# A change to a kernel

A Trainium2 kernel in Tile for eight cores. Each change is traced through the code before it is run; then its result is given, and at the end why.

## The inputs

From the reference program:

~~~python
kernel_name = 'mk_seq_postln_d1_jaxref_r4_fd86f1'
_drawn_inputs = setup_float32
def setup_float32(seed: int=0):
    np.random.seed(seed)
    _w = jnp.asarray
    def _L0_attn_setup():
        import math
        import jax, jax.numpy as jnp
        import numpy as np
        N_HEADS = 16
        D_EMBED = 256
        key = jax.random.key(0)
        ks = jax.random.split(key, 5)
        b, l, d = (2, 512, D_EMBED)
        return {'x': jax.random.normal(ks[0], (b, l, d), dtype=jnp.float32), 'w_in': jax.random.normal(ks[1], (3 * d, d), dtype=jnp.float32) * 0.02, 'b_in': jax.random.normal(ks[2], (3 * d,), dtype=jnp.float32) * 0.02, 'w_out': jax.random.normal(ks[3], (d, d), dtype=jnp.float32) * 0.02, 'b_out': jax.random.normal(ks[4], (d,), dtype=jnp.float32) * 0.02}
    _L0_attn_in = _L0_attn_setup()
    def _L0_ffn_setup():
        import jax, jax.numpy as jnp
        import numpy as np
        N_HEAD = 16
        N_ACTIVE = 4
        D_MODEL = 256
        D_ATTN = 64
        B = 4
        S = 512
        key = jax.random.key(0)
        ks = jax.random.split(key, 6)
        sc = 1.0 / np.sqrt(D_MODEL).astype(np.float32)
        return {'x': jax.random.normal(ks[0], (B, S, D_MODEL), jnp.float32), 'Wq': jax.random.normal(ks[1], (D_MODEL, N_HEAD * D_ATTN), jnp.float32) * sc, 'bq': jnp.zeros((N_HEAD * D_ATTN,), jnp.float32), 'Wk': jax.random.normal(ks[2], (D_MODEL, N_HEAD * D_ATTN), jnp.float32) * sc, 'bk': jnp.zeros((N_HEAD * D_ATTN,), jnp.float32), 'Wv': jax.random.normal(ks[3], (D_MODEL, N_HEAD * D_ATTN), jnp.float32) * sc, 'bv': jnp.zeros((N_HEAD * D_ATTN,), jnp.float32), 'Wr': jax.random.normal(ks[4], (D_MODEL, N_HEAD), jnp.float32) * sc, 'br': jnp.zeros((N_HEAD,), jnp.float32), 'Wo': jax.random.normal(ks[5], (N_ACTIVE * D_ATTN, D_MODEL), jnp.float32) * (1.0 / np.sqrt(N_ACTIVE * D_ATTN).astype(np.float32)), 'bo': jnp.zeros((D_MODEL,), jnp.float32)}
    _L0_ffn_in = _L0_ffn_setup()
    _d = {'L0_attn_x': _L0_attn_in['x'], 'L0_attn_w_in': _L0_attn_in['w_in'], 'L0_attn_b_in': _L0_attn_in['b_in'], 'L0_attn_w_out': _L0_attn_in['w_out'], 'L0_attn_b_out': _L0_attn_in['b_out'], 'L0_ffn_Wq': _L0_ffn_in['Wq'], 'L0_ffn_bq': _L0_ffn_in['bq'], 'L0_ffn_Wk': _L0_ffn_in['Wk'], 'L0_ffn_bk': _L0_ffn_in['bk'], 'L0_ffn_Wv': _L0_ffn_in['Wv'], 'L0_ffn_bv': _L0_ffn_in['bv'], 'L0_ffn_Wr': _L0_ffn_in['Wr'], 'L0_ffn_br': _L0_ffn_in['br'], 'L0_ffn_Wo': _L0_ffn_in['Wo'], 'L0_ffn_bo': _L0_ffn_in['bo']}
    _x0 = _d['L0_attn_x']
    _d['L0_attn_x'] = jax.random.normal(jax.random.fold_in(jax.random.key(0), 1), (4, 2048, 256), dtype=_x0.dtype)
    del _x0
    return _d
def setup_float32(seed=0):
    import zlib
    import numpy as np
    out = dict(_drawn_inputs(seed))
    spreads = {'L0_ffn_bq': (0.0, 0.8),
     'L0_ffn_bk': (0.0, 0.8),
     'L0_ffn_bv': (0.0, 0.1),
     'L0_ffn_br': (0.0, 0.1),
     'L0_ffn_bo': (0.0, 0.1)}
    factors = {'L0_attn_b_in': 5.613}
    for name, (base, spread) in spreads.items():
        noise = np.random.default_rng([zlib.crc32(name.encode()), seed]).standard_normal(out[name].shape)
        drawn = base * np.exp(spread * noise) if base else spread * noise
        out[name] = jnp.asarray(drawn.astype(out[name].dtype))
    for name, factor in factors.items():
        out[name] = (out[name] * factor).astype(out[name].dtype)
    return out
def setup_inputs():
    return {k: jnp.asarray(v).astype(jnp.bfloat16) for k, v in setup_float32(0).items()}
~~~

## The kernel

This version passes the check below. Parts that the changes do not touch are left out, as marked.

~~~python
from contextlib import ExitStack
import concourse.bass as bass
from concourse import mybir
from concourse.replica_groups import PhysicalAddress, get_dma_mask_from_physical, logical_to_physical_core_id
BF = mybir.dt.bfloat16
F32 = mybir.dt.float32
I32 = mybir.dt.int32
U32 = mybir.dt.uint32
ALU = mybir.AluOpType
ACT = mybir.ActivationFunctionType
EPS = 1e-5
PIECES = [1, 1, 1, 1, 2, 1, 2]
REC_LO, REC_HI = 1e-30, 1e25
def input_shard_spec():
    return {"L0_attn_x": (("core_a", "core_b"), "hbm", None)}
def kernel(tc, ins, outs):
    nc = tc.nc
    out = outs[0]
    x = ins["L0_attn_x"]
    w_in, b_in = ins["L0_attn_w_in"], ins["L0_attn_b_in"]
    w_out, b_out = ins["L0_attn_w_out"], ins["L0_attn_b_out"]
    Wq, Wk, Wv = ins["L0_ffn_Wq"], ins["L0_ffn_Wk"], ins["L0_ffn_Wv"]
# ... lines 23 to 31 left out
    ):
        xT = [cp.tile([128, 2, 512], BF, name=f"xT{g}") for g in range(2)]
        woutT = cp.tile([128, 2, 256], BF, name="woutT")
        won_sb = cp.tile([128, 2, 256], BF, name="won_sb")
        wv_sb = cp.tile([128, 2, 256], BF, name="wv_sb")
        wk_sb = cp.tile([128, 2, 1024], BF, name="wk_sb")
        wq_sb = cp.tile([128, 2, 1024], BF, name="wq_sb")
        wvv_sb = cp.tile([128, 2, 1024], BF, name="wvv_sb")
        bvi_sb = cp.tile([128, 2], BF, name="bvi_sb")
        boutc_sb = cp.tile([128, 2], BF, name="boutc_sb")
        bout_sb = cp.tile([1, 256], BF, name="bout_sb")
        wr_sb = cp.tile([128, 2, 16], BF, name="wr_sb")
        br_sb = cp.tile([1, 16], BF, name="br_sb")
        bqr_sb = cp.tile([16, 2, 64], BF, name="bqr_sb")
        bv_sb = cp.tile([128, 1024], BF, name="bv_sb")
        bo_sb = cp.tile([128, 256], BF, name="bo_sb")
        wvin = w_in[:, :].rearrange("(c i t d) f -> c i d t f", c=2, i=8, t=3)
        ones_sb = cp.tile([128, 128], BF, name="ones_sb")
        nc.vector.memset(ones_sb[:], 1.0)
        ident = cp.tile([128, 128], BF, name="ident")
        nc.gpsimd.affine_select(out=ident[:], in_=ones_sb[:], pattern=[[-1, 128]],
                                compare_op=ALU.is_equal, fill=0.0, base=0, channel_multiplier=1)
        epsc = cp.tile([128, 1], F32, name="epsc")
        nc.vector.memset(epsc[:], EPS)
        sq = cp.tile([128, 1], F32, name="sq")
# ... lines 57 to 73 left out
        zer = cp.tile([128, 512], BF, name="zer")
        nc.vector.memset(zer[:], 0.0)
        mhalf = cp.tile([128, 4], F32, name="mhalf")
        nc.vector.memset(mhalf[:], -0.5)
        brow = cp.tile([128, 256], BF, name="brow")
        nc.vector.memset(brow[:], 0.0)
        Vo = [cp.tile([128, 2, 4, 65], BF, name=f"Vo{i}") for i in range(4)]
        Vp = [cp.tile([128, 2, 4, 65], BF, name=f"Vp{i}") for i in range(4)]
        QT = [cp.tile([128, 2, 256], BF, name=f"QT{i}") for i in range(4)]
        KTo = [cp.tile([128, 2, 256], BF, name=f"KTo{i}") for i in range(4)]
        KTp = [cp.tile([128, 2, 256], BF, name=f"KTp{i}") for i in range(4)]
        KT, V = KTo + KTp, Vo + Vp
        for i in range(4):
            nc.gpsimd.memset(Vo[i][:, :, :, 64:65], 1.0)
        wc = cp.tile([128, 2, 256], BF, name="wc")
        x1 = cp.tile([128, 8, 256], BF, name="x1")
        x1T = [cp.tile([128, 2, 256], BF, name=f"x1T{u}") for u in range(4)]
        x1b = cp.tile([128, 8, 256], F32, name="x1b")
        lgo = cp.tile([1, 16], F32, name="lgo")
        lga = cp.tile([1, 8, 16], F32, name="lga")
        lg = cp.tile([1, 16], F32, name="lg")
        wrb = cp.tile([128, 32], BF, name="wrb")
        gb = cp.tile([128, 32], BF, name="gb")
        w32 = cp.tile([128, 32], BF, name="w32")
        wrow = cp.tile([128, 16], BF, name="wrow")
        nc.vector.memset(wrow[:], 0.0)
        ltok = cp.tile([128, 144], BF, name="ltok")
        cneg = cp.tile([128, 128], BF, name="cneg")
        nc.vector.memset(cneg[:], -1.0 / 256)
        br32 = cp.tile([1, 16], F32, name="br32")
        v8 = cp.tile([1, 8], F32, name="v8")
        i8 = cp.tile([1, 8], U32, name="i8")
        nc.gpsimd.tensor_scalar(br32[:], br_sb[:], 1024.0, None, ALU.mult)
        blocks = [[0, 1], [2, 3], [4], [5], [6], [7], [7]]
        HALF = {5: 0, 6: 1}
        gats = [cp.tile([64 if i in HALF else 128, 8, len(ts), 256], BF, name=f"gat{i}") for i, ts in enumerate(blocks)]
        sem0 = [3 + sum(PIECES[:i]) for i in range(len(blocks))]
        NS = 3 + sum(PIECES) + 2
        flo = cp.tile([1, 1], F32, name="flo")
        fla = cp.tile([1, 8, 1], F32, name="fla")
        gatS = cp.tile([128, 8, 8, 256], BF, name="gatS")
# ... lines 115 to 117 left out
        with tc.psum_pool(name="ps1", bufs=1) as ps1:
            def warm(n):
                w = ps1.tile([128, 512], F32, name="warm")
                for _ in range(n):
                    nc.tensor.matmul(w[:], lhsT=zer[:, 0:128], rhs=zer[:], start=True, stop=True)
            pm = ps1.tile([128, 512], F32, name="pm")
            if True:
                warm(5)
                pwc = [ps1.tile([128, 256], F32, name=f"pwc{ic}", tag="y", bufs=4) for ic in range(2)]
# ... lines 127 to 136 left out
                def prep0():
                    pr = ps1.tile([128, 512], F32, name="pr", tag="px1", bufs=2)
                    for c in range(2):
                        nc.tensor.matmul(pr[:, c * 16:(c + 1) * 16], lhsT=ident[:], rhs=wr_sb[:, c, :], start=c == 0, stop=False,
                                         skip_group_check=True)
                        for o in range(2):
                            nc.tensor.matmul(pr[:, c * 16:(c + 1) * 16], lhsT=cneg[:], rhs=wr_sb[:, o, :], start=False, stop=o == 1,
                                             skip_group_check=True)
                    nc.vector.tensor_copy(wrb[:], pr[:, 0:32])
                def prep1():
                    pg = ps1.tile([128, 512], F32, name="pg", tag="px1", bufs=2)
                    for c in range(2):
                        for o in range(2):
                            nc.tensor.matmul(pg[:, c * 16:(c + 1) * 16], lhsT=won_sb[:, o, c * 128:(c + 1) * 128],
                                             rhs=wrb[:, o * 16:(o + 1) * 16], start=c == 0 and o == 0, stop=o == 1, skip_group_check=True)
                    return pg
                def prep2():
                    pw = ps1.tile([128, 512], F32, name="pw", tag="px1", bufs=2)
# ... lines 155 to 166 left out
                def prep3():
                    pt = ps1.tile([128, 512], F32, name="pt", tag="px1", bufs=2)
                    nc.tensor.matmul(pt[:, 0:128], lhsT=ones_sb[:], rhs=wrow[:].unsqueeze(1).broadcast_to((128, 8, 16)),
                                     start=True, stop=False, skip_group_check=True)
                    for t in range(8):
                        for c in range(2):
                            nc.tensor.matmul(pt[:, t * 16:(t + 1) * 16], lhsT=xT[t // 4][:, c, t % 4 * 128:(t % 4 + 1) * 128],
                                             rhs=w32[:, c * 16:(c + 1) * 16], start=False, stop=c == 1, skip_group_check=True)
                    nc.tensor.matmul(pt[:, 128:144], lhsT=bqr_sb[:].rearrange("h r d -> h (r d)"), rhs=ident[0:16, 0:16],
                                     start=False, stop=True, skip_group_check=True)
                    return pt
                pb = ps1.tile([1, 512], F32, name="pb", tag="px1", bufs=2)
# ... lines 179 to 181 left out
                mvs = [cp.tile([128, 4, 2], F32, name=f"mv{g}") for g in range(2)]
                sqv = [cp.tile([128, 4], F32, name=f"sqv{g}") for g in range(2)]
                rsb = [cp.tile([128, 4], BF, name=f"rsb{g}") for g in range(2)]
                rstd = [cp.tile([128, 4], F32, name=f"rstd{g}") for g in range(2)]
                nmr = [cp.tile([128, 4], F32, name=f"nmr{g}") for g in range(2)]
                def bns(u, mid=None):
                    st = cp.tile([128, 2, 6], F32, name=f"bst{u}")
                    for j in range(2):
                        nc.vector.bn_stats(st[:, j, :], ys[u][:, j, :])
                        if j == 0 and mid:
                            mid()
                    return st
                def bna(u, st):
                    for j in range(2):
                        nc.vector.bn_aggr(mvs[u // 2][:, u % 2 * 2 + j, :], st[:, j, :])
                def scales(g):
                    nc.scalar.activation(sqv[g][:], mvs[g][:, :, 1], ACT.Ln, bias=epsc[:])
                    nc.scalar.activation(rsb[g][:], sqv[g][:], ACT.Exp, scale=-0.5)
                    nc.scalar.activation(rstd[g][:], sqv[g][:], ACT.Exp, scale=-0.5)
                def shift(g):
                    nc.vector.scalar_tensor_tensor(nmr[g][:], mvs[g][:, :, 0], -1.0, rstd[g][:], ALU.mult, ALU.mult)
                px1s = {}
                def norm(u, j, eng):
                    g, k = u // 2, u % 2 * 2 + j
                    if eng is nc.scalar:
                        eng.activation(x1[:, u * 2 + j, :], ys[u][:, j, :], ACT.Identity, bias=nmr[g][:, k:k + 1], scale=rstd[g][:, k:k + 1])
                    else:
                        eng.tensor_scalar(x1[:, u * 2 + j, :], ys[u][:, j, :], mvs[g][:, k, 0:1], rstd[g][:, k:k + 1], ALU.subtract, ALU.mult)
                def sums(g):
                    for k in range(4):
                        t = g * 4 + k
                        nc.tensor.matmul(pm[0:1, 0:16], lhsT=rsb[g][:, k:k + 1], rhs=ltok[:, t * 16:(t + 1) * 16],
                                         start=t == 0, stop=t == 7)
                def transp(u):
                    t = ps1.tile([128, 2, 256], BF, name="px1", tag="y" if u > 1 else "px1", bufs=4 if u > 1 else 2)
                    px1s[u] = t
                    for j in range(2):
                        for c in range(2):
                            nc.tensor.transpose(t[:, c, j * 128:(j + 1) * 128], x1[:, u * 2 + j, c * 128:(c + 1) * 128], ident[:])
                def evac(u, cpy):
                    cpy(x1T[u][:], px1s[u][:])
                def unit(u):
                    y = ps1.tile([128, 2, 256], F32, name="y", bufs=4)
                    ys.append(y)
                    for j in range(2):
                        o = u % 2 * 256 + j * 128
                        for c in range(2):
                            nc.tensor.matmul(y[:, j, :], lhsT=xT[u // 2][:, c, o:o + 128], rhs=wc[:, c, :],
                                             start=j == 0 and c == 0, stop=False, skip_group_check=True)
                    if u == 0:
                        prep0()
                    nc.tensor.matmul(y[:], lhsT=ones_sb[:], rhs=brow[:].unsqueeze(1).broadcast_to((128, 2, 256)),
                                     start=False, stop=True, skip_group_check=True)
                V_, A_ = nc.vector, nc.scalar
                def bns_act(u):
                    sm = cp.tile([128, 2], F32, name="sm")
                    negm = cp.tile([128, 2], F32, name="negm")
                    sqs = cp.tile([128, 2], F32, name="sqs")
                    for j in range(2):
                        junk = wp.tile([128, 256], BF, name="junk")
                        nc.scalar.activation(junk[:], ys[u][:, j, :], ACT.Identity, accum_out=sm[:, j:j + 1])
                    nc.scalar.activation(negm[:], sm[:], ACT.Copy, scale=-1.0 / 256)
                    for j in range(2):
                        junk = wp.tile([128, 256], BF, name="junk")
                        nc.scalar.activation(junk[:], ys[u][:, j, :], ACT.Square, bias=negm[:, j:j + 1], accum_out=sqs[:, j:j + 1])
                    nc.gpsimd.tensor_scalar(mvs[u // 2][:, u % 2 * 2:u % 2 * 2 + 2, 0], negm[:], -1.0, None, ALU.mult)
                    nc.gpsimd.tensor_scalar(mvs[u // 2][:, u % 2 * 2:u % 2 * 2 + 2, 1], sqs[:], 1.0 / 256, None, ALU.mult)
                unit(0)
                st = {0: bns(0)}
# ... lines 251 to 277 left out
                shift(1)
                nc.vector.tensor_tensor(lgo[:], pm[0:1, 0:16], br32[:], ALU.add)
                nc.vector.memset(bv_sb[0:1, 0:1], 0.0)
                nc.vector.memset(bo_sb[0:1, 0:1], 0.0)
# ... lines 282 to 293 left out
                cc.wait_inc(cc.sems[0], 16, acquire=[lga[:]])
                nc.vector.tensor_tensor(lg[:], lga[:, bass.ds(pair0, 1), :], lga[:, bass.ds(pair0 + 1, 1), :], ALU.add)
                nc.vector.max(v8[:], lg[:])
                nc.vector.max_index(i8[:], v8[:], lg[:])
                evac(0, nc.vector.tensor_copy)
                evac(1, nc.vector.tensor_copy)
        wqs = [cp.tile([128, 2, 128], BF, name=f"wqs{p}") for p in range(2)]
        wks = [cp.tile([128, 2, 128], BF, name=f"wks{p}") for p in range(2)]
        wvs = cp.tile([128, 2, 256], BF, name="wvs")
        bqs = [cp.tile([128, 1], F32, name=f"bqs{p}") for p in range(2)]
        bvs = cp.tile([128, 256], BF, name="bvs")
        def heads(engine):
            return nc.values_load_multi_w_load_instructions(
                i8[0:1, 0:4], engines=[engine], min_val=0, max_val=15,
                skip_runtime_bounds_check_because="max_index over 16 logits returns 0..15")[1]
        def pick(cpy, dst, src, a, h):
            cpy(dst[:, :, a * 64:(a + 1) * 64], src[:, :, bass.ds(h * 64, 64)])
        hv = heads(mybir.EngineType.DVE)
        hp = heads(mybir.EngineType.Pool)
        def pick_bias(a):
            p, r = a // 2, a % 2
            nc.gpsimd.tensor_copy(bqs[p][r * 64:(r + 1) * 64, :], ltok[r * 64:(r + 1) * 64, bass.ds(hp[a] + 128, 1)])
# ... lines 316 to 330 left out
        for a in range(4):
            nc.gpsimd.tensor_copy(bvs[:, a * 64:(a + 1) * 64], bv_sb[:, bass.ds(hp[a] * 64, 64)])
        steps = [(b, i) for b, ts in enumerate(blocks) for i in range(4 if b in HALF else 8 * len(ts))]
        with (
            tc.psum_pool(name="ps", bufs=2, reuse_waits="tile") as ps,
            tc.psum_pool(name="pacc", bufs=1, reuse_waits="tile") as pacc,
        ):
            def first():
                for p in range(2):
                    pk = ps.tile([128, 1024], F32, name="pk", tag="S")
                    pq = pacc.tile([128, 512], F32, name=f"pq0{p}", tag=f"acc{p}")
                    for w_s, o in ((wqs, pq), (wks, pk)):
                        for c in range(2):
                            nc.tensor.matmul(o[:, 0:256], lhsT=w_s[p][:, c, :], rhs=x1T[0][:, c, :],
                                             start=c == 0, stop=c == 1)
                    nc.scalar.copy(KT[0][:, p, :], pk[:, 0:256])
                    nc.vector.tensor_scalar(QT[0][:, p, :], pq[:, 0:256], bqs[p][:], None, ALU.add)
            def proj_k(n, p):
                pk = ps.tile([128, 256], F32, name="pk", tag="aux")
                for c in range(2):
                    nc.tensor.matmul(pk[:], lhsT=wks[p][:, c, :], rhs=x1T[n][:, c, :],
                                     start=c == 0, stop=c == 1)
                nc.vector.tensor_copy(KT[n][:, p, :], pk[:])
            def proj_q(n, p):
                pq = ps.tile([128, 256], F32, name="pq", tag="aux")
                for c in range(2):
                    nc.tensor.matmul(pq[:], lhsT=wqs[p][:, c, :],
                                     rhs=x1T[n][:, c, :], start=c == 0, stop=c == 1)
                nc.vector.tensor_scalar(QT[n][:, p, :], pq[:], bqs[p][:], None, ALU.add)
            def proj_v(kt):
                pv = ps.tile([128, 256], F32, name="pv", tag="aux")
                for c in range(2):
                    nc.tensor.matmul(pv[:], lhsT=x1T[kt // 2][:, c, kt % 2 * 128:(kt % 2 + 1) * 128], rhs=wvs[:, c, :], start=c == 0, stop=c == 1)
                nc.vector.tensor_tensor(V[kt // 2][:, kt % 2, :, 0:64], pv[:].rearrange("p (h d) -> p h d", h=4),
                                        bvs[:].rearrange("p (h d) -> p h d", h=4), ALU.add)
            wo_sb = cp.tile([128, 2, 256], BF, name="wo_sb")
            def load_wo():
                fi = cp.tile([1, 4], F32, name="fi")
                nc.gpsimd.tensor_copy(fi[:], i8[:, 0:4])
                cmpm = cp.tile([1, 4, 4], F32, name="cmpm")
                for a in range(4):
                    nc.gpsimd.tensor_scalar(cmpm[:, a, :], fi[:], fi[:, a:a + 1], None, ALU.is_lt)
                rkf = cp.tile([1, 4], F32, name="rkf")
                nc.vector.tensor_reduce(rkf[:], cmpm[:], mybir.AxisListType.X, ALU.add)
                rki = cp.tile([1, 4], I32, name="rki")
                nc.vector.tensor_copy(rki[:], rkf[:])
# ... lines 377 to 380 left out
            woc = cp.tile([128, 2, 256], BF, name="woc")
            xr = cp.tile([128, 2, 256], BF, name="xr")
            def center():
                wm = cp.tile([128, 3], F32, name="wm")
                nc.vector.tensor_reduce(wm[:, 0:2], wo_sb[:], mybir.AxisListType.X, ALU.add)
                nc.vector.tensor_reduce(wm[:, 2:3], x1b[:, 7, :], mybir.AxisListType.X, ALU.add)
                nc.gpsimd.tensor_scalar(wm[:], wm[:], -1.0 / 256, None, ALU.mult)
                for c in range(2):
                    nc.gpsimd.tensor_scalar(woc[:, c, :], wo_sb[:, c, :], wm[:, c:c + 1], None, ALU.add)
                nc.gpsimd.tensor_copy(xr[:, 0, :], x1b[:, 6, :])
                nc.gpsimd.tensor_scalar(xr[:, 1, :], x1b[:, 7, :], wm[:, 2:3], None, ALU.add)
            def send_peer(sem, srcs, dsts):
                for arm in tc.SwitchCoreId([mybir.EngineType.Pool], n=128):
                    rank = arm.logical % 8
                    src = logical_to_physical_core_id(arm.logical)
                    dst = logical_to_physical_core_id(arm.logical - rank + (rank ^ 1))
                    pa = PhysicalAddress.from_phys(dst, node_id=arm.pa.node_id)
                    mask = get_dma_mask_from_physical(src, dst)
                    for a, b in zip(srcs, dsts):
                        cc.remote_dma(b[:], a[:], remote_sem=sem, pid=pa.pnc, routing_id=pa.rid, dma_engine_mask=mask)
                    assert bin(mask).count("1") == 16
                cc.wait_inc(sem, 16 * len(srcs), acquire=[b[:] for b in dsts])
            Ps, Ss = {}, {}
            def qk(s):
                b, i = steps[s]
                ts = blocks[b]
                n = len(ts)
                S = ps.tile([128, 2, 2, 256], F32, name="S", tag="S")
                for u in range(4 if b in HALF else 0):
                    kt, q0 = i * 4 + u, 128 + 64 * HALF[b]
                    ksl = slice((kt % 2) * 128, (kt % 2 + 1) * 128)
                    for p in range(2):
                        for r in range(2):
                            nc.tensor.matmul(S[:, r, p, u * 64:(u + 1) * 64], lhsT=KT[kt // 2][r * 64:(r + 1) * 64, p, ksl],
                                             rhs=QT[3][r * 64:(r + 1) * 64, p, q0:q0 + 64], start=True, stop=True)
                for u in range(0 if b in HALF else 3 - n):
                    kt = i * (3 - n) + u
                    ksl = slice((kt % 2) * 128, (kt % 2 + 1) * 128)
                    q0 = ts[0] % 2 * 128
                    for p in range(2):
                        for r in range(2):
                            nc.tensor.matmul(S[:, r, p, u * 128 * n:(u + 1) * 128 * n] if n == 1 else S[:, r, p, :],
                                             lhsT=KT[kt // 2][r * 64:(r + 1) * 64, p, ksl],
                                             rhs=QT[ts[0] // 2][r * 64:(r + 1) * 64, p, q0:q0 + 128 * n], start=True, stop=True)
                Ss[s] = S
            def first_qk(p):
                S = ps.tile([128, 2, 2, 256], F32, name="S", tag="S")
                for r in range(2):
                    nc.tensor.matmul(S[:, r, 0, :], lhsT=KT[0][r * 64:(r + 1) * 64, p, 0:128],
                                     rhs=QT[0][r * 64:(r + 1) * 64, p, :], start=True, stop=True)
                Ss[0, p] = S
            def first_ex():
                P = ppool.tile([128, 2, 2, 256], BF, name="P")
                for p in range(2):
                    nc.scalar.activation(P[:, :, p, :], Ss.pop((0, p))[:, :, 0, :], ACT.Exp, scale=0.125)
                Ps[0] = P
            def ex(s):
                P = ppool.tile([128, 2, 2, 256], BF, name="P")
                if s == len(steps) - 1:
                    S = Ss.pop(s)
                    Pe = cp.tile([128, 2, 2, 128], BF, name="Pe")
                    for m in range(2):
                        nc.scalar.activation(Pe[:] if m else P[:, :, :, 0:128], S[:, :, :, m * 128:(m + 1) * 128], ACT.Exp, scale=0.125)
                    Ps[s] = P
                    Pend.append(Pe)
                    return
                nc.scalar.activation(P[:], Ss.pop(s)[:], ACT.Exp, scale=0.125)
                Ps[s] = P
            accs = {}
            Pend = []
            def av(s, m):
                b, i = steps[s]
                ts = blocks[b]
                P = Ps[s] if m == 0 else Ps.pop(s)
                if b in HALF:
                    j = HALF[b]
                    if ("h", j) not in accs:
                        accs["h", j] = pacc.tile([128, 4, 65], F32, name=f"acch{j}", tag=f"acc{1 - j}")
                    if s == len(steps) - 1 and m:
                        P = Pend[0]
                    for u in range(2):
                        kt, o = 4 * i + 2 * m + u, u * 64 if P in Pend else (2 * m + u) * 64
                        for r in range(2):
                            for p in range(2):
                                nc.tensor.matmul(accs["h", j][p * 64:(p + 1) * 64, r, :], lhsT=P[:, r, p, o:o + 64],
                                                 rhs=V[kt // 2][:, kt % 2, p * 2 + r, :], start=kt == 0 and r == 0, stop=kt == 15,
                                                 skip_group_check=True)
                    return
                t, kt = (ts[m], i) if len(ts) == 2 else (ts[0], 2 * i + m)
                if t not in accs:
                    accs[t] = pacc.tile([128, 4, 65], F32, name=f"acc{t}", tag=f"acc{t % 2}")
                for a in range(4):
                    p, r = a // 2, a % 2
                    nc.tensor.matmul(accs[t][:, a, :], lhsT=P[:, r, p, m * 128:(m + 1) * 128],
                                     rhs=V[kt // 2][:, kt % 2, a, :], start=kt == 0 and a == 0, stop=kt == 15,
                                     skip_group_check=True)
            ov = out[:, :, :].rearrange("b (h t p) f -> p (b h) t f", h=2, t=8)
            if True:
                recs = cp.tile([128, 8, 4], F32, name="recs")
                def tail_a(b):
                    ts = blocks[b]
                    n = len(ts)
                    O = wp.tile([128, 2, 4, 64], BF, name="O")
                    for m, t in enumerate(ts):
                        rec = recs[:, t, :].unsqueeze(2)
                        nc.vector.reciprocal(rec, accs[t][:, :, 64:65])
                        nc.vector.tensor_tensor(O[:, m], accs[t][:, :, 0:64], rec.broadcast_to((128, 4, 64)), ALU.mult)
                    return O
                def tail_b(b, O):
                    ts = blocks[b]
                    n = len(ts)
                    po = ps.tile([128, 2, 2, 256], BF, name="po", tag="aux")
                    for m in range(n):
                        for c in range(2):
                            nc.tensor.transpose(po[:, 0, m, c * 128:(c + 1) * 128], O[:, m, c * 2:(c + 1) * 2, :].rearrange("p a d -> p (a d)"), ident[:])
                    OT = wp.tile([128, 2, 256], BF, name="OT")
                    nc.vector.tensor_copy(OT[:, 0:n], po[:, 0, 0:n])
                    return OT
                def tail_ah(j):
                    O = wp.tile([128, 2, 4, 64], BF, name="O")[:, 0, 0:2, :]
                    rec = recs[:, 7, 2 * j:2 * j + 2].unsqueeze(2)
                    nc.vector.reciprocal(rec, accs["h", j][:, 0:2, 64:65])
                    nc.vector.tensor_tensor(O, accs["h", j][:, 0:2, 0:64], rec.broadcast_to((128, 2, 64)), ALU.mult)
                    return O
                def tail_bh(O, tag="aux"):
                    OT = wp.tile([128, 2, 256], BF, name="OT")[:, 0, 0:128]
                    po = ps.tile([128, 2, 2, 256 if tag == "aux" else 512], BF, name="poh", tag=tag)
                    nc.tensor.transpose(po[:, 0, 0, 0:128], O.rearrange("p r d -> p (r d)"), ident[:])
                    nc.vector.tensor_copy(OT, po[:, 0, 0, 0:128])
                    return OT
                def tail_z(b):
                    ts = blocks[b]
                    z = ps.tile([128, 2, 256], F32, name="z", tag="aux")
                    nc.tensor.matmul(z[:, 0, :], lhsT=ones_sb[0:1, :], rhs=bo_sb[0:1, :], start=True, stop=False, skip_group_check=True)
                    for c in range(2):
                        nc.tensor.matmul(z[:, 0, c * 128:(c + 1) * 128], lhsT=x1T[ts[0] // 2][:, c, ts[0] % 2 * 128:(ts[0] % 2 + 1) * 128], rhs=ident[:],
                                         start=False, stop=False, skip_group_check=True)
                    return z
                def tail_zr(b):
                    z = ps.tile([128, 2, 256], F32, name="z", tag="aux")
                    if b in HALF:
                        nc.tensor.matmul(z[0:64, 0, :], lhsT=ident[:, 64 * HALF[b]:64 * HALF[b] + 64], rhs=xr[:, 1, :], start=True, stop=False, skip_group_check=True)
                    else:
                        nc.tensor.matmul(z[:, 0, :], lhsT=ident[:], rhs=xr[:, 0, :], start=True, stop=False, skip_group_check=True)
                    return z
                def tail_last(OT, z):
                    for c in range(2):
                        nc.tensor.matmul(z[0:64, 0, :], lhsT=OT[:, c * 64:(c + 1) * 64], rhs=woc[:, c, :],
                                         start=False, stop=c == 1, skip_group_check=True)
                    junk = cp.tile([64, 256], BF, name="junk")
                    ssq = wp.tile([64, 2], F32, name="ssq")
                    nc.scalar.activation(junk[:], z[0:64, 0, :], ACT.Square, accum_out=ssq[:, 0:1])
                    nc.scalar.activation(ssq[:, 1:2], ssq[:, 0:1], ACT.Ln, bias=epsc[0:64], scale=1.0 / 256)
                    rs2 = wp.tile([64, 1], F32, name="rs2l")
                    nc.scalar.activation(rs2[:], ssq[:, 1:2], ACT.Exp, scale=-0.5)
                    snd = wp.tile([128, 1, 256], BF, name="snd1")[0:64]
                    nc.scalar.activation(snd[:, 0, :], z[0:64, 0, :], ACT.Copy, scale=rs2[:])
                    return snd
                def tail_c(b, OT, z=None):
                    ts = blocks[b]
                    n = len(ts)
                    half = b in HALF
                    R = 64 if half else 128
                    pre = z is not None
                    if z is None:
                        z = ps.tile([128, 2, 256], F32, name="z", tag="aux")
                    for m, t in enumerate(ts):
                        for c in range(2):
                            nc.tensor.matmul(z[0:R, m, :], lhsT=OT[:, c * 64:(c + 1) * 64] if half else OT[:, m, c * 128:(c + 1) * 128],
                                             rhs=wo_sb[:, c, :], start=c == 0 and m == 0 and not pre, stop=c == 1, skip_group_check=True)
                    if not pre:
                        zf = wp.tile([128, 2, 256], F32, name="zf", bufs=2)[0:R]
                        for m, t in enumerate(ts):
                            nc.vector.tensor_tensor(zf[:, m, :], z[0:R, m, :], x1b[0:R, t, :], ALU.add)
                        z = zf
                    st2 = wp.tile([R, 2, 6], F32, name=f"st{R}")
                    mv2 = wp.tile([R, 2, 2], F32, name=f"mv{R}")
                    for m in range(n):
                        nc.vector.bn_stats(st2[:, m, :], z[0:R, m, :])
                    rs2 = wp.tile([R, 2], F32, name=f"rs{R}")
                    def aggr():
                        for m in range(n):
                            nc.vector.bn_aggr(mv2[:, m, :], st2[:, m, :])
                    def rstd():
                        (nc.vector if b >= 4 else nc.gpsimd).tensor_scalar(rs2[:, 0:n], mv2[:, 0:n, 1], EPS, None, ALU.add)
                        nc.gpsimd.tensor_tensor(rs2[:, 0:n], rs2[:, 0:n], mhalf[0:R, 0:n], ALU.pow)
                    def scale():
                        snd = wp.tile([128, n, 256], BF, name=f"snd{n}")[0:R]
                        for m in range(n):
                            nc.vector.tensor_scalar(snd[:, m, :], z[0:R, m, :], mv2[:, m, 0:1], rs2[:, m:m + 1], ALU.subtract, ALU.mult)
                        return snd
                    if half:
                        return aggr, rstd, scale
                    aggr()
                    rstd()
                    return scale
                def send(b, snd):
                    gat = gats[b]
                    R = (64 if b in HALF else 128) // PIECES[b]
                    for i in range(PIECES[b]):
                        sl = slice(R * i, R * (i + 1))
                        cc.remote_dma_broadcast_einops(gat[sl].rearrange("p r t f -> p r (t f)"), snd[sl].rearrange("p t f -> p (t f)"),
                                                       remote_sem=cc.sems[sem0[b] + i], repeat="R p f -> S p R f")
                def store(b):
                    gat = gats[b]
                    R = (64 if b in HALF else 128) // PIECES[b]
                    for i in range(PIECES[b]):
                        sl = slice(R * i, R * (i + 1))
                        r0 = 64 * HALF.get(b, 0) + R * i
                        cc.wait_inc(cc.sems[sem0[b] + i], 16, acquire=[gat[sl]])
                        for m, t in enumerate(blocks[b]):
                            (nc.scalar if b == 6 and i == 0 else nc.sync).dma_start(out=ov[r0:r0 + R, :, t, :], in_=gat[sl, :, m, :])
                def flags_sum(okb):
                    pf = ps.tile([128, 2, 2, 256], F32, name="pf", tag="S")[0:1, 0, 0]
                    nc.tensor.matmul(pf[:, 0:32], lhsT=ones_sb[:, 0:1], rhs=okb[:], start=True, stop=True)
                    return pf
                def flags_send(pf):
                    nc.vector.tensor_reduce(flo[:], pf[:, 0:32], mybir.AxisListType.X, ALU.add)
                    cc.remote_dma_broadcast_einops(fla[:], flo[:], remote_sem=cc.sems[NS - 2], repeat="R p f -> S p R f")
                    cc.wait_inc(cc.sems[NS - 2], 16, acquire=[fla[:]])
                def slow():
                    snds = wk_sb[:].rearrange("p c (t f) -> p (c t) f", f=256)
                    for t in range(8):
                        acc = pacc.tile([128, 4, 65], F32, name="accS", tag=f"acc{t % 2}")
                        for a in range(4):
                            p, r = a // 2, a % 2
                            rsl = slice(r * 64, (r + 1) * 64)
                            S = [ps.tile([128, 2, 2, 256], F32, name=f"S{h}", tag="S") for h in range(2)]
                            mx = wp.tile([128, 4], F32, name="mx")
                            for h in range(2):
                                for n in range(4):
                                    nc.tensor.matmul(S[h][:, n // 2, n % 2, :], lhsT=QT[t // 2][rsl, p, t % 2 * 128:t % 2 * 128 + 128],
                                                     rhs=KT[h * 4 + n][rsl, p, :], start=True, stop=True)
                                nc.vector.tensor_reduce(mx[:, h:h + 1], S[h][:].rearrange("p a b k -> p (a b k)"), mybir.AxisListType.X, ALU.max)
                            nc.vector.tensor_tensor(mx[:, 2:3], mx[:, 0:1], mx[:, 1:2], ALU.max)
                            nc.vector.tensor_scalar(mx[:, 3:4], mx[:, 2:3], -0.125, None, ALU.mult)
                            for h in range(2):
                                P = ppool.tile([128, 2, 2, 256], BF, name="P")
                                nc.scalar.activation(P[:], S[h][:], ACT.Exp, scale=0.125, bias=mx[:, 3:4])
                                pp = ps.tile([128, 8, 128], BF, name="pp", tag="aux")
                                for k in range(8):
                                    nc.tensor.transpose(pp[:, k, :], P[:, k // 4, k // 2 % 2, k % 2 * 128:k % 2 * 128 + 128], ident[:])
                                PT = ppool.tile([128, 8, 128], BF, name="PT", tag="P")
                                nc.vector.tensor_copy(PT[:], pp[:])
                                for k in range(8):
                                    kt = h * 8 + k
                                    nc.tensor.matmul(acc[:, a, :], lhsT=PT[:, k, :], rhs=V[kt // 2][:, kt % 2, a, :],
                                                     start=kt == 0 and a == 0, stop=kt == 15, skip_group_check=True)
                        accs[t] = acc
                        blocks.append([t])
                        b = len(blocks) - 1
                        z = tail_z(b)
                        snd = tail_c(b, tail_b(b, tail_a(b)), z)()
                        nc.vector.tensor_copy(snds[:, t, :], snd[:, 0, :])
                        blocks.pop()
                    cc.remote_dma_broadcast_einops(gatS[:].rearrange("p r t f -> p r (t f)"), wk_sb[:].rearrange("p c f -> p (c f)"),
                                                   remote_sem=cc.sems[NS - 1], repeat="R p f -> S p R f")
                    cc.wait_inc(cc.sems[NS - 1], 16, acquire=[gatS[:]])
                    for t in range(8):
                        nc.gpsimd.dma_start(out=ov[:, :, t, :], in_=gatS[:, :, t, :])
                if True:
                    first()
                    for p in range(2):
                        first_qk(p)
                        proj_k(1, p)
                    first_ex()
                    qk(1)
                    N = len(steps)
                    kwork = [(n, p) for n in (2, 3) for p in range(2)]
                    qwork = [(n, p) for n in range(1, 4) for p in range(2)]
                    qdue = {1: 10, 2: 28, 3: 44}
                    vdone, vstep, vsent = 0, {}, N
                    avn, avm = 0, 0
                    todo = []
                    credit, hold = 0, 0
                    def fb(s, b, O):
                        z = tail_zr(b) if b == 5 else zs.get(b)
                        OT = tail_bh(O) if b in HALF else tail_b(b, O)
                        todo.append((N - 1 if b in HALF else s + (2 if s < N - 8 else 1), fc, b, (OT, z)))
                    def fc(s, b, x):
                        todo.append((N + 1 if b in HALF else s + 1 if s >= N - 8 else s, fd, b, tail_c(b, *x)))
                    def fd(s, b, scale):
                        send(b, scale())
                        if b not in HALF:
                            store(b)
                    zs = {}
                    def fz(s, b, _):
                        zs[b] = tail_zr(b)
                    todo.append((N - 10, fz, 4, None))
                    todo.append((N - 1, fz, 6, None))
                    for s in range(N):
# ... lines 672 to 675 left out
                        if s == 24:
                            center()
                        credit = min(credit + 430, 500) if s < N - 8 else min(credit + 500, 700)
                        vnow = qnow = False
                        while credit > 0:
                            b, i = steps[avn]
                            kt = i if len(blocks[b]) == 2 else 2 * i + avm
                            av_ok = avn < s and s >= hold and (vstep.get(kt, N) + 1 < s if kt < 8 else s >= vsent + 5)
                            late = sorted((w for w in todo if w[0] <= s), key=lambda w: w[1] is fz)
                            if kwork and len(kwork) >= 4 - s:
                                if len(kwork) < 4 - s:
                                    break
                                proj_k(*kwork.pop(0))
                                credit -= 262
                                if not kwork:
                                    send_peer(cc.sems[1], KTo, KTp)
                                if len(kwork) < 4 - s:
                                    break
                            elif late and (s < N - 8 or not av_ok or late[0][1] is fb and late[0][2] in HALF):
                                todo.remove(late[0])
                                late[0][1](s, *late[0][2:])
                                credit -= 0 if late[0][1] is fd else 240 * len(blocks[late[0][2]])
                            elif qwork and not qnow and (s >= qdue[qwork[0][0]] or s < hold):
                                proj_q(*qwork.pop(0))
                                qnow = True
                                credit -= 262
                            elif vdone < 8 and not vnow and not kwork:
                                proj_v(vdone)
                                vstep[vdone] = s
# ... lines 705 to 707 left out
                                if vdone == 8:
                                    send_peer(cc.sems[2], Vo, Vp)
                                    vsent = s
                                    for t in range(8):
                                        nc.gpsimd.tensor_tensor(x1b[:, t, :], x1[:, t, :], bo_sb[:], ALU.add)
                            elif av_ok:
                                av(avn, avm)
                                credit -= 132
                                avm += 1
                                if avm == 2:
                                    avn, avm = avn + 1, 0
                                    if avn == N or steps[avn][0] != b:
                                        todo.append((s + (2 if s < N - 8 or b in HALF else 1), fb, b, tail_ah(HALF[b]) if b in HALF else tail_a(b)))
                                        if len(blocks[b]) == 2:
                                            hold = s + 2
                            else:
                                break
                        if s + 2 < N:
                            qk(s + 2)
                    assert [w[0] for w in todo] == [N + 1]
                    while avn < N:
                        av(avn, avm)
                        avn, avm = (avn, 1) if avm == 0 else (avn + 1, 0)
                    wt = ps.tile([128, 2, 2, 256], F32, name="wt", tag="S")
                    for i in range(2):
                        nc.tensor.matmul(wt[:, 0], lhsT=zer[:, 0:128], rhs=zer[:], start=True, stop=True)
                    B = len(blocks) - 1
                    O = tail_ah(1)
                    aggr, rstd, scale = todo[0][3]
                    aggr()
                    ok = wp.tile([128, 32], F32, name="ok")
                    okb = wp.tile([128, 32], BF, name="okb")
                    rv = recs[:].rearrange("p t a -> p (t a)")
                    nc.vector.tensor_scalar(ok[:], rv, REC_LO, None, ALU.is_ge)
                    rstd()
                    nc.vector.scalar_tensor_tensor(okb[:], rv, REC_HI, ok[:], ALU.is_le, ALU.mult)
                    OT = tail_bh(O, "S")
                    flags_send(flags_sum(okb))
                    snd = scale()
                    send(B - 1, snd)
                    snd = tail_last(OT, zs[6])
                    fs = wp.tile([1, 1], F32, name="fs")
                    fi32 = wp.tile([1, 1], I32, name="fi32")
                    nc.vector.tensor_reduce(fs[:], fla[:].rearrange("p r f -> p (r f)"), mybir.AxisListType.X, ALU.add)
                    nc.vector.tensor_copy(fi32[:], fs[:])
                    send(B, snd)
                    store(B - 1)
                    store(B)
                    fv = nc.values_load(fi32[0:1, 0:1], min_val=0, max_val=8 * 128 * 32)
                    with tc.If(fv < 8 * 128 * 32):
                        slow()
~~~

## The check

Each version is built for the chip and then run in the instruction-level simulator with its race detector on. The run must end, and the outputs must be finite and agree with the reference within bounds. A version can fail by a data race, a semaphore race, a deadlock, NaN or inf, wrong values, a read of memory that it has not written, or a refusal by the build. The simulator fills memory that was never written with NaN and refuses most reads of bytes that still belong to an earlier tile. Tile gives a tile its slot at its first write; tiles of one tag take their slots in the order in which the code first writes them, while other ready work may be reordered; a deadlock over slots is found when the kernel is built. The race detector takes semaphore waits and drains, with what follows from them, as order. Queue order serves between TensorE's matmuls and transposes, except in the row-tile case below; on another engine it does not order a compute instruction's write after an earlier compute instruction's read, whatever the distance. It also counts as data races, when nothing orders them, two engines on one PSUM bank and 32-partition quadrant, reads included; two matmuls from different row tiles of one tiling mode into one bank and quadrant; and two Pool instructions in which different Q7 cores both read or both write the same 16 partitions, the cores being counted from each operand's start partition. A wait on an engine's compute instruction covers its earlier compute instructions. Most reads of SBUF or PSUM bytes last written under another tensor's name are refused, padding included.

## Change 1, to the kernel above

~~~diff
--- before.py
+++ after.py
@@ -350,7 +350,9 @@
                 for c in range(2):
                     nc.tensor.matmul(pk[:], lhsT=wks[p][:, c, :], rhs=x1T[n][:, c, :],
                                      start=c == 0, stop=c == 1)
-                nc.vector.tensor_copy(KT[n][:, p, :], pk[:])
+                for h in range(2 if n == 1 and p == 1 else 1):
+                    sl = slice(h * 128, (h + 1) * 128) if n == 1 and p == 1 else slice(0, 256)
+                    nc.vector.tensor_copy(KT[n][:, p, sl], pk[:, sl])
             def proj_q(n, p):
                 pq = ps.tile([128, 256], F32, name="pq", tag="aux")
                 for c in range(2):
@@ -405,6 +407,14 @@
                 b, i = steps[s]
                 ts = blocks[b]
                 n = len(ts)
+                if s == 1:
+                    S = [pacc.tile([128, 512], F32, name=f"S1{r}", tag=f"acc{r}") for r in range(2)]
+                    for p in range(2):
+                        for r in range(2):
+                            nc.tensor.matmul(S[r][:, p * 256:(p + 1) * 256], lhsT=KT[0][r * 64:(r + 1) * 64, p, 128:256],
+                                             rhs=QT[0][r * 64:(r + 1) * 64, p, :], start=True, stop=True)
+                    Ss[s] = S
+                    return
                 S = ps.tile([128, 2, 2, 256], F32, name="S", tag="S")
                 for u in range(4 if b in HALF else 0):
                     kt, q0 = i * 4 + u, 128 + 64 * HALF[b]
@@ -444,7 +454,11 @@
                     Ps[s] = P
                     Pend.append(Pe)
                     return
-                nc.scalar.activation(P[:], Ss.pop(s)[:], ACT.Exp, scale=0.125)
+                if s == 1:
+                    for r, S in enumerate(Ss.pop(s)):
+                        nc.scalar.activation(P[:, r].rearrange("p a q -> p (a q)"), S[:], ACT.Exp, scale=0.125)
+                else:
+                    nc.scalar.activation(P[:], Ss.pop(s)[:], ACT.Exp, scale=0.125)
                 Ps[s] = P
             accs = {}
             Pend = []
@@ -640,11 +654,12 @@
                         nc.gpsimd.dma_start(out=ov[:, :, t, :], in_=gatS[:, :, t, :])
                 if True:
                     first()
-                    for p in range(2):
-                        first_qk(p)
-                        proj_k(1, p)
+                    first_qk(0)
+                    proj_k(1, 0)
+                    first_qk(1)
                     first_ex()
                     qk(1)
+                    proj_k(1, 1)
                     N = len(steps)
                     kwork = [(n, p) for n in (2, 3) for p in range(2)]
                     qwork = [(n, p) for n in range(1, 4) for p in range(2)]
@@ -734,22 +749,20 @@
                     B = len(blocks) - 1
                     O = tail_ah(1)
                     aggr, rstd, scale = todo[0][3]
-                    aggr()
                     ok = wp.tile([128, 32], F32, name="ok")
                     okb = wp.tile([128, 32], BF, name="okb")
                     rv = recs[:].rearrange("p t a -> p (t a)")
                     nc.vector.tensor_scalar(ok[:], rv, REC_LO, None, ALU.is_ge)
+                    aggr()
+                    nc.vector.scalar_tensor_tensor(okb[:], rv, REC_HI, ok[:], ALU.is_le, ALU.mult)
                     rstd()
-                    nc.vector.scalar_tensor_tensor(okb[:], rv, REC_HI, ok[:], ALU.is_le, ALU.mult)
                     OT = tail_bh(O, "S")
                     flags_send(flags_sum(okb))
                     snd = scale()
                     send(B - 1, snd)
                     snd = tail_last(OT, zs[6])
-                    fs = wp.tile([1, 1], F32, name="fs")
                     fi32 = wp.tile([1, 1], I32, name="fi32")
-                    nc.vector.tensor_reduce(fs[:], fla[:].rearrange("p r f -> p (r f)"), mybir.AxisListType.X, ALU.add)
-                    nc.vector.tensor_copy(fi32[:], fs[:])
+                    nc.vector.tensor_reduce(fi32[:], fla[:].rearrange("p r f -> p (r f)"), mybir.AxisListType.X, ALU.add)
                     send(B, snd)
                     store(B - 1)
                     store(B)
~~~

### Trace

1. The hunks in order.
 - `proj_k`: for n=1, p=1 the evacuation of `pk` (tag "aux") into `KT[1][:, 1, :]` becomes two copies of 128 columns. Otherwise it is one copy with `slice(0, 256)`.
 - `qk(1)`: it writes two new pacc tiles, `S10` (tag acc0) and `S11` (tag acc1), [128,512] F32, in place of one tile of tag "S".
 - `ex(1)`: two activations, one per tile, into `P[:, r]`.
 - Prologue: `first_ex()` and `qk(1)` move ahead of `proj_k(1, 1)`.
 - End: `aggr()` moves after the `ok` compare, `okb` moves ahead of `rstd()`, and `fs` goes: `tensor_reduce` writes `fi32` (I32) directly.

2. `proj_k` split. For (1,1), h=0 gives 0:128 and h=1 gives 128:256; together they cover what `KT[n][:, p, :]` covered. Every other call has one trip over 0:256. Both copies run on VectorE and read one bank, after the stop of the c=1 matmul, and write disjoint columns. Tile tracks both as accessors of `pk`, so the aux slot is freed after the second. `send_peer(cc.sems[1], KTo, KTp)` reads KT[1] whole, with both halves written. Complete.

3. PSUM space. Tag S is 2×2×256×4 = 4096 B, two banks, times bufs=2: four banks. Tag aux is at most one bank times two. acc0 and acc1 are one bank each. The sum is 8 banks. The new tiles are 512×4 = 2048 B, the size of `pq0{p}` ([128,512] F32), so the slots do not grow. It fits exactly as before.

4. Does `qk(1)` compute the same scores? blocks[0] = [0,1], so n=2 and step 1 has i=1; 3−n = 1, so u=0 and kt=1. That gives KT[0], ksl = 128:256, q0 = 0, QT[0][..., 0:256]. The new lines read `KT[0][r*64:(r+1)*64, p, 128:256]` and `QT[0][r*64:(r+1)*64, p, :]`: identical. The product for (r, p) lands in `S[r][:, p*256:(p+1)*256]`, and `P[:, r].rearrange("p a q -> p (a q)")` places column p*256+q at P[:, r, p, q]. `av` reads `P[:, r, p, m*128:...]`, which agrees. All 512 columns of each tile are written by p=0 and p=1 before the read, so no NaN column arises.

5. Row tiles. With r=0 the stationary operand starts at partition 0, with r=1 at 64: two row tiles that may run together. The Trainium skill's PSUM page says different row tiles may not be in one bank at once. Here r=0 writes only the acc0 slot and r=1 only acc1. The two writes to S10 (p=0, p=1) come from one row tile, where TensorE order serves. `start=True` at p=1 clears bits over the bank, not data, and nothing accumulates there. So the p=0 scores survive.

6. Do the previous and next owners of acc0 and acc1 clash?
 - Before: `pq00` and `pq01` are written in `first()`, and each is read by the VectorE `tensor_scalar` into QT[0][:, p, :]. S10 and S11 also read QT[0] as rhs, both p, so those reads are producers of what the new matmuls need, besides the slot release.
 - After: `accs[0]` (tag acc0) and `accs[1]` (tag acc1) come from `av`. When is the first `av`? kwork has 4 items and the loop breaks after one per step while `len(kwork) < 4 - s`: s=0 leaves 3, s=1 leaves 2, s=2 leaves 1, s=3 leaves 0. `proj_v` needs `not kwork`, so vstep[0] is at least 4, and `vstep.get(kt, N) + 1 < s` puts av(0,0) at s≥6.
 The call of `ex` stands in lines 672-675, left out. The printed `Ps.pop(s)` for step 1 needs Ps[1], and qk runs two steps ahead; the line itself is not seen. The slot of accs[0] waits for the release of S10, whose only reader is the ScalarE exponential.

7. Could that be a deadlock? ScalarE needs S10 and S11 filled. TensorE fills them after VectorE has evacuated pq, which depends only on `first()`. No link leads back through accs or through the aux tag. With bufs=1, the sequence pq → S1 → acc per tag is the order in which the code writes them. The cycle does not exist.

8. Tag S without step 1: pk, pk, first_qk(0), first_qk(1), then qk(2) at s=0. Each first_qk waits for a ScalarE copy of a pk; qk(2) waits for `first_ex`, already issued. One tile fewer, hence only looser.

9. Prologue order. `first_ex` pops (0,0) and (0,1), both put in by the two `first_qk` calls before it. `qk(1)` uses KT[0] and QT[0] from `first()`. KT[1][:, 1] is first needed by qk(2) (kt=2), issued at the end of s=0, after `proj_k(1, 1)`. Its `pk` is aux, following that of proj_k(1,0). Nothing reads KT[1] early.

10. Bank conflict between engines: ScalarE reads S10 while TensorE may write aux or S banks, which are other banks. `first_ex` reads slots of S. The next writer of acc0 is held by the slot. No shared bank remains unordered.

11. `ex(1)` operands: the PSUM input [128,512] F32 is one bank, the output 512 contiguous BF in SBUF. s=1 is not `len(steps) - 1`. `Ss.pop(s)` yields the list and nothing else pops key 1. Legal for ScalarE.

12. End order. `ok` reads recs, complete after `tail_ah(1)` just above. `aggr()` writes mv2, and `rstd()` for b=5 (`b >= 4`: VectorE, then a GpSimd pow) still follows it; `scale()` follows `rstd()`. `okb` reads `ok` and recs and still precedes `flags_sum(okb)`. Part of these tiles' history sits in printed `tail_c`; none of the dependences is reversed, and Tile places the waits.

13. `fi32` directly from `tensor_reduce`. Input: fla [1,8,1] as [1,8] F32; output [1,1] I32 in SBUF, a 4-byte dtype at its own tile. Values: flo is 128×32 = 4096 per core, eight give 32768, exact in the engine's fp32. Is the conversion on output legal? The passing code already has VectorE convert F32 to I32 on write (`rki` from `rkf`), and the Vector page gives fp32 compute with integer operands converted. One question is left: whether the builder counts an add with an integer output as low-precision accumulation. The Trainium skill does not say; no printed line shows a refusal, and I32 is no narrower than F32. With the result 32768, `fv < 8 * 128 * 32` is false and `slow()` is skipped as before. The wait on `cc.sems[NS - 2]` with `acquire=[fla[:]]` stays in `flags_send`, ahead of the reduce.

14. Weighing. The riskiest new access is the reuse of the acc0 and acc1 banks for the step-1 scores; it is closed by the row tiles having separate banks and by av(0,0) coming at s≥6 behind the slot release. The residual doubt is the integer-output reduce at the build. The forecast is a pass, with a refusal by the build as the likeliest alternative.

Verdict before the run: it passes the check (chance of passing: 71 in 100).

### Result

The version was refused by the build.

~~~text
ValueError: Not accumulating in float32! This might be a precision bug. Fix or silence `with nc.allow_low_precision(reason=...):`
~~~

## Trying a fix

Step 13 left this fault open: the builder does count an add reduction with an I32 output as accumulation outside float32. The line is the changed `tensor_reduce(fi32[:], ...)`, whose output tile is I32. The other printed add reductions, into `rkf`, `wm` and `flo`, have F32 outputs, so none needs mending.

~~~diff
--- before.py
+++ after.py
@@ -763,5 +763,7 @@
                     snd = tail_last(OT, zs[6])
                     fi32 = wp.tile([1, 1], I32, name="fi32")
-                    nc.vector.tensor_reduce(fi32[:], fla[:].rearrange("p r f -> p (r f)"), mybir.AxisListType.X, ALU.add)
+                    fs = wp.tile([1, 1], F32, name="fs")
+                    nc.vector.tensor_reduce(fs[:], fla[:].rearrange("p r f -> p (r f)"), mybir.AxisListType.X, ALU.add)
+                    nc.vector.tensor_copy(fi32[:], fs[:])
                     send(B, snd)
                     store(B - 1)
~~~

The sum goes into F32 `fs`, and a VectorE copy converts it to `fi32`, as the passing kernel did, so the message should go. `fs` takes back the SBUF space it had. The build stopped at the end of the code, so slot deadlocks and races from `S10`, `S11` and the new prologue order are still untested. The bank and slot arguments look sound, which makes a pass likely. Chance of passing: 86 in 100.

The patched version passed the check.

The run confirms that the F32 sum removes the refusal and that the rest of the change passes together; no hunk was tested alone, and the patched version was not run on a chip. The patch cures the fault for the check and adds no ordering beyond the data dependence. It gives up one part of the change, the removal of `fs` and its copy.

## Why change 1 failed

The builder refuses an adding `tensor_reduce` whose output is not float32, unless it stands under `nc.allow_low_precision(reason=...)`. The message gives both the float32 demand and that exemption, and the patch bears out that the output tile's dtype decides. Before the change `fs` protected these lines: it took the sum in F32, and a `tensor_copy`, which accumulates nothing, made the integer. The sum itself was never in doubt: eight integer counts that total 32768 are exact in fp32.

On a chip. The build refuses this version, so no program exists and nothing reaches a chip.

On a chip. The build refuses this version, so no program exists and nothing reaches a chip.

The trace in hindsight. Step 13 reached the right instruction and asked the right question, "whether the builder counts an add with an integer output as low-precision accumulation". It then let the question go with "no printed line shows a refusal, and I32 is no narrower than F32". Width was assumed to be the test; the message asks for float32 itself. The `rki` line cited as precedent is a `tensor_copy`, which accumulates nothing.

The printed code offered better evidence. `load_wo` reduces into `rkf`, F32, and only then copies to `rki`, I32; the old tail did the same with `fs` and `fi32`. The check counts any refusal by the build as a failure. Step 14 kept this refusal as its residual doubt but weighted it too low.

No second fault showed, and the patched version keeps the rest of the change as it stands. Step 6's count of `av(0,0)` at s≥6 holds: `kwork` empties at s=3, so `proj_v(0)` runs at s=4 at the earliest.

To carry over. When a change makes an adding `tensor_reduce` write a tile that is not float32, expect the builder to refuse it unless `nc.allow_low_precision(reason=...)` covers it. Here the sum was exact and the integer as wide as F32, and it was refused all the same.
